# Two layers of grouped cross-attention and mixture-of-experts feed-forward, with gates

A Trainium2 kernel in raw Bass, and a series of changes to it. Each change is traced through the code, then its result is given.

Each layer runs cross-attention and then a mixture-of-experts feed-forward block. Every engine has its own instruction stream, and inside a block explicit semaphore waits alone order the streams and the DMAs. In attention, the sync queue places split keys and queries into `k_turned` and `q_turned`, with eight slots per tensor, and the PE, scalar and vector engines work on different heads at a time. In the feed-forward part, the PE computes a shared expert in four groups of 512 tokens and slips `table_sum` matmuls between those products; the sums multiply one-hots from the gpsimd queue (`slot_hot`) and the vector queue (`tile_hot`) to build a routing table in PSUM bank 4. The table then drives the gathers and accumulating scatters around the expert products of the routed part.

## The inputs

The reference program's inputs, by name, type and shape:

~~~text
x: float32 [4, 512, 512]
ctx_512: float32 [4, 512, 128]
g_xattn: float32 [2]
g_ffn: float32 [2]
L0_ffn_w_gate: float32 [512, 8]
L0_ffn_w_gate_up: float32 [8, 512, 512]
L0_ffn_w_down: float32 [8, 256, 512]
L0_ffn_w_sh_gate_up: float32 [512, 2048]
L0_ffn_w_sh_down: float32 [1024, 512]
L1_ffn_gate_w: float32 [512, 32]
L1_ffn_wg: float32 [32, 512, 192]
L1_ffn_wu: float32 [32, 512, 192]
L1_ffn_wd: float32 [32, 192, 512]
L1_ffn_sg: float32 [512, 384]
L1_ffn_su: float32 [512, 384]
L1_ffn_sd: float32 [384, 512]
~~~

## The kernel

This version passes the check below. Parts that the changes do not touch are left out, as marked.

~~~python
from contextlib import ExitStack
import concourse.bass as bass
from concourse import mybir
ALU = mybir.AluOpType
ACT = mybir.ActivationFunctionType
AX = mybir.AxisListType
F32 = mybir.dt.float32
F32R = mybir.dt.float32r
I32 = mybir.dt.int32
P = 128
B, S, H = 4, 512, 512
TOK = B * S
TT = TOK // P
TPB = S // P
QH, KVH = 32, 8
D = H // QH
G = QH // KVH
KVD = KVH * D
EPS = 1e-5
UNITS = B * KVH
RING = 8
LAG_MAX, LAG_NEG, LAG_EXP, LAG_OUT = 1, 2, 3, 4
SLOTS = TPB * G
PAIR = 2 * D
PLACES = 7
AHEAD = 4
TURN_NEG_AT, TURN_Q_AT, TURN_OUT_AT, SCALE_AT = 2, 5, 6, 14
COPY_OUT_AT, COPY_NEG_AT, COPY_Q_AT = 1, 3, 6
# ... lines 29 to 34 left out
RING_ORDER = [entry for k in range(KVH) for entry in ring_order(k)]
RING_BANK = {entry: i % 3 for i, entry in enumerate(RING_ORDER)}
RING_BANK[RING_ORDER[-1]] = 1
def make_attention(nc, layer, t):
    x = t["x"]
    with ExitStack() as ctx:
        def sb(name, shape, dt=F32):
            return ctx.enter_context(nc.sbuf_tensor(f"{name}_{layer}", shape, dt))
        def sem(name):
            return t["sem"]("attn_" + name)
        score_ps = ctx.enter_context(nc.psum_tensor(f"score_ps_{layer}", [P, 2, 2, S], F32))
        ring_ps = ctx.enter_context(nc.psum_tensor(f"ring_ps_{layer}", [P, 3, S], F32))
        out_ps = ctx.enter_context(nc.psum_tensor(f"out_ps_{layer}", [P, S], F32))
# ... lines 48 to 92 left out
        def batch_head(b, k, lag):
            return b + (k - lag) // KVH, (k - lag) % KVH
        def past(b, k, n):
            return not isinstance(b, int) or b * KVH + k >= n
# ... lines 97 to 100 left out
        def max_place(b, k, i):
            lag, n = LAG_MAX - (i + AHEAD) // SLOTS, (i + AHEAD) % SLOTS
            return lag, n, stage(b, k, lag)
        def ring(k, what, i=0):
            return ring_ps[:, RING_BANK[k, what, i], :]
        block = ctx.enter_context(nc.Block())
        @block.sync
        def _(sp):
            def load_x(b):
                sp.dma_start(x[:, b * TPB:(b + 1) * TPB, :],
                             t["x_rows"][b * S:(b + 1) * S, :].rearrange("(n p) d -> p n d", p=P)).then_inc(x_loaded[b], 16)
            load_x(0)
            sp.dma_start(ctx_T[:], t["ctx_T"]).then_inc(ctx_T_loaded, 16)
            for i, g in enumerate((t["g_xattn"], t["g_ffn"])):
                sp.dma_start(gate_raw[:, i:i + 1], g[layer:layer + 1].rearrange("(a n) -> a n", a=1).to_broadcast([P, 1])
                             ).then_inc(gate_loaded, 16)
            sp.dma_start(ctx_tok[:], t["ctx"].rearrange("b (n p) d -> p (b n) d", p=P)).then_inc(ctx_loaded, 16)
            for b in range(1, B):
                load_x(b)
            def place(b, k):
                if stage(b, k, 0) is None:
                    return
                sp.wait_ge(k_lo_made, b + 1)
                sp.nop(nofuse=True)
                sp.wait_ge(q_split, b * (KVH // 2) + (2 * (k // 4) + 2))
                sp.nop(nofuse=True)
                if past(b, k, RING):
                    sp.wait_ge(scored, b * (2 * TPB * KVH) + 2 * TPB * (k - RING + 1))
                    sp.nop(nofuse=True)
                if past(b, k, 2):
                    sp.wait_ge(placed[k % 2], b * (16 * PLACES * KVH // 2) + 16 * PLACES * (k // 2))
                    sp.nop(nofuse=True)
                half, rows = k // 4, slice((k % 4) * PAIR, (k % 4 + 1) * PAIR)
                for part, src in ((0, k_hi), (1, k_lo), (2, k_hi)):
                    sp.dma_start(k_turned[part:P:4, k, :].bitcast(F32), src[rows, half, bass.ds(b * S, S)].bitcast(F32)
                                 ).then_inc(placed[k % 2], 16)
                for part, src in ((0, q_hi), (1, q_hi), (2, q_lo)):
                    sp.dma_start(q_turned[part:P:4, k, :, :].bitcast(F32), src[rows, half, :, :].bitcast(F32)
                                 ).then_inc(placed[k % 2], 16)
                sp.dma_start(q_turned[3:P:4, k, :, :].bitcast(F32), no_max[:]).then_inc(placed[k % 2], 16)
            def place_max(b, k):
                if (u := stage(b, k, LAG_NEG)) is None:
                    return
                par, slot = (k - LAG_NEG) % 2, (k - LAG_NEG) % RING
                sp.wait_ge(max_copied, u + 1)
                for part in range(2):
                    sp.dma_start(q_turned[3 + 4 * part:P:64, slot, :, :].bitcast(F32),
                                 max_rows[part * G:(part + 1) * G, par, :].bitcast(F32)).then_inc(max_placed[par], 16)
            def step(b, k):
                place(b, k)
                place_max(b, k)
            sp.wait_ge(filled, 2)
            steps(sp, step)
        @block.gpsimd
        def _(pool):
            pool.memset(minus_half[:], -0.5).then_inc(pool_set, 1)
            pool.memset(no_max[:], 0.0).then_inc(filled, 1)
            pool.memset(k_turned[:].bitcast(F32), -1.0).then_inc(filled, 1)
            pool.memset(v_ones[:], 0.0).then_inc(pool_set, 1)
# ... lines 160 to 162 left out
            def root(b, n=0):
                tiles = slice(b * TPB, (b + 1) * TPB)
                pool.wait_ge(ln_var, n + b + 1)
                pool.tensor_tensor(out=rstd[:, tiles], in0=mean_var[:, tiles, 1], in1=minus_half[:, tiles], op=ALU.pow
                                   ).then_inc(ln_rstd, 1)
            def put_v(b, k):
                if (u := stage(b, k, LAG_MAX)) is None:
# ... lines 170 to 176 left out
            def split_max(b, k):
# ... lines 178 to 187 left out
                pool.tensor_tensor(out=max_parts[:, par, :, G:2 * G], in0=maxima[:, par, :, :],
                                   in1=max_parts[:, par, :, 0:G].bitcast(F32), op=ALU.subtract).then_inc(max_split, 1)
            def split_q(b, k):
                if (turn := turn_of(b, k)) is None:
# ... lines 192 to 194 left out
                if past(b, k, 5):
                    for par in range(2):
                        pool.wait_ge(placed[par], b * (16 * PLACES * KVH // 2) + 32 * PLACES * ((k + 3) // 4 - 1))
                        pool.nop(nofuse=True)
                pool.nop(nofuse=True)
                pool.tensor_copy(q_hi[:, half, pair, :], q_raw[:, pair, :]).then_inc(q_hi_made, 1)
                pool.wait_ge(q_hi_made, turn + 1)
                pool.nop(nofuse=True)
                pool.tensor_tensor(out=q_lo[:, half, pair, :], in0=q_raw[:, pair, :], in1=q_hi[:, half, pair, :].bitcast(F32),
                                   op=ALU.subtract).then_inc(q_split, 1)
            def add_x(b, k):
                if (u := stage(b, k, LAG_OUT)) is None:
# ... lines 207 to 232 left out
        def _(pe):
            ident, ident_r = t["ident"], t["ident_r"]
            def ring_bank_free(b, k, what, i=0):
                at = RING_ORDER.index((k, what, i))
                for back in range(1, len(RING_ORDER)):
# ... lines 238 to 253 left out
                    elif not isinstance(b0, int) or -3 <= b0 * KVH + k0 < UNITS:
                        return pe.wait_ge(q_copied, b0 * (KVH // 2) + (k0 + 3) // 2 + 1)
            def turn_q(b, k):
                if (turn := turn_of(b, k)) is None:
# ... lines 258 to 282 left out
            def head_rows(a):
                return slice(64 * a, 64 * a + 64)
# ... lines 285 to 343 left out
        def _(act):
            act.wait_ge(gate_loaded, 32)
            act.activation(gate[:], gate_raw[:], ACT.Tanh).then_inc(gate_ready, 1)
            act.wait_ge(ctx_T_loaded, 16)
            for b in range(B):
                act.activation(k_hi[:, :, b * S:(b + 1) * S], ctx_T[:, :, b * S:(b + 1) * S], ACT.Copy).then_inc(k_hi_made, 1)
            def copy_q(b, k):
                if (turn := turn_of(b, k)) is None:
                    return
                act.wait_ge(q_turns, turn + 1)
                if past(b, k, 1):
                    act.wait_ge(q_split, turn + (-1))
                act.activation(q_raw[:, (k + 3) // 2 % 2, :], ring(k, "q"), ACT.Copy).then_inc(q_copied, 1)
            def copy_max(b, k):
                if (u := stage(b, k, LAG_NEG)) is None:
                    return
                par = (k - LAG_NEG) % 2
                act.wait_ge(max_turned, u + 1)
                if past(b, k, LAG_NEG + 2):
                    act.wait_ge(max_placed[par], 16 * u + (0 if par == 0 else -16))
                act.activation(max_rows[:, par, :], ring(k, "neg")[0:2 * G, :], ACT.Copy).then_inc(max_copied, 1)
            def exp(b, k, c, pair):
                if (u := stage(b, k, LAG_EXP)) is None:
                    return
                act.wait_ge(scored, 2 * TPB * u + 2 * c + pair + 1)
                if past(b, k, LAG_EXP + 1) or c >= 2:
                    act.wait_ge(pv_done, TPB * u + (c - 1))
                act.activation(probs[:, c % 2, pair, :, :], score_ps[:, pair, :, :], ACT.Exp,
                               scale=float(D) ** -0.5).then_inc(exped, 1)
            def copy_out(b, k):
                if (u := stage(b, k, LAG_OUT)) is None:
                    return
                act.wait_ge(pv_done, TPB * u + TPB)
                if past(b, k, LAG_OUT + 1):
                    act.wait_ge(out_turned, u + 0)
                act.activation(out_rows[:], out_ps[:], ACT.Copy).then_inc(out_copied, 1)
            def step(b, k):
                for n in range(2 * TPB):
                    exp(b, k, n // 2, n % 2)
                    if n == COPY_OUT_AT:
                        copy_out(b, k)
                    if n == COPY_NEG_AT:
                        copy_max(b, k)
                    if n == COPY_Q_AT:
                        copy_q(b, k)
            copy_q(-1, 5)
            copy_q(-1, 7)
            steps(act, step)
        @block.vector
        def _(dve):
            def moments(b, n=0):
# ... lines 395 to 398 left out
                for i in tiles:
                    dve.bn_aggr(mean_var[:, i, :], stats[:, i, :]).then_inc(ln_stats, 1)
                dve.wait_ge(ln_stats, 2 * TPB * (n + b) + 2 * TPB)
                var = mean_var[:, b * TPB:(b + 1) * TPB, 1]
                dve.tensor_scalar(var, var, EPS, None, ALU.add).then_inc(ln_var, 1)
            def normalize(b, c):
                tile = slice(b * TPB + c, b * TPB + c + 1) if isinstance(b, int) else bass.ds(b * TPB + c, 1)
                dve.tensor_scalar(xh[:, c, :, :, :].rearrange("p a u e -> p u a e"),
                                  x[:, tile, :].rearrange("p t (u a e) -> p (t u) a e", u=KVH, a=2),
                                  mean_var[:, tile, 0:1].rearrange("p a o -> p (a o)"), rstd[:, tile],
                                  ALU.subtract, ALU.mult).then_inc(ln_done, 1)
            def next_batch(b, n):
                c, rest = divmod(n, 4)
                if rest:
                    return
                if c == 0:
                    dve.wait_ge(ln_rstd, B)
                    dve.wait_ge(q_turns, b * (KVH // 2) + KVH // 2)
                normalize(b + 1 if isinstance(b, int) else (b + 1) % B, c)
            def split_k(b):
# ... lines 419 to 423 left out
            moments(0)
            dve.wait_ge(ln_rstd, 1)
            for c in range(TPB):
                normalize(0, c)
            split_k(0)
            def take_max(b, k, i):
# ... lines 430 to 436 left out
                col = 2 * (h % 2) + h // 2
                dve.tensor_reduce(maxima[:, par, c, col:col + 1], ring(k, "max", i), AX.X, ALU.max).then_inc(max_taken, 1)
            def scale_out(b, k):
                if (u := stage(b, k, LAG_OUT)) is None:
# ... lines 441 to 449 left out
            def step(b, k):
# ... lines 451 to 454 left out
                if isinstance(b, int) and b == B and k >= 1:
                    dve.wait_ge(x_added, KVH * k)
                    moments(k - 1, B)
                for n in range(SLOTS):
# ... lines 459 to 465 left out
SCHED = P + 8
PRODUCTS = ((0, 0), (0, 1), (1, 0))
SOFT_SEMS = ("gathered_a", "gathered_b", "accumulated_a", "accumulated_b")
def make_ffn(nc, layer, t):
    x, gate = t["x"], t["gates"][:, 1:2]
    E, F, FS, K = t["E"], t["F"], t["FS"], t["K"]
    HC = H // P
    FC = FS // P
    FK = 2
    FW = F // FK
    NBK = 2
    ROWS = TOK + P
    PAIRS = TT * K
    HOTS = min(4, 2 * HC * F // 512)
    EVERY, DOWN = (4 * HC, 0) if layer == 0 else (3, TPB * FC)
    GU = 6 * HC * FC // EVERY
    TABLE_BANK = 4
    def hots_by(g, done, down=0):
        return (g - 1) * (GU + DOWN) + done // EVERY + down
    with ExitStack() as ctx:
        def sb(name, shape, dt=F32):
            return ctx.enter_context(nc.sbuf_tensor(f"{name}_f{layer}", shape, dt))
        def sem(name):
            return t["sem"]("ffn_" + name)
        def soft_sem(name):
            return t["soft_sems"][layer][name]
        def dram(name, shape, dt=F32):
            return nc.dram_tensor(f"{name}_f{layer}", shape, dt, kind="Internal").ap()
        bank = ctx.enter_context(nc.psum_tensor(f"bank_f{layer}", [P, 8, 512], F32))
# ... lines 495 to 498 left out
        with ExitStack() as first_use:
            xh = first_use.enter_context(nc.sbuf_tensor(f"xh_f{layer}", [P, 2, TPB, H], F32))
# ... lines 501 to 504 left out
        with ExitStack() as first_use:
            first_use.enter_context(nc.sbuf_tensor(f"w_gu_even_f{layer}", [P, HC, 2 * F], F32))
            slot_hot = first_use.enter_context(nc.sbuf_tensor(f"slot_hot_f{layer}", [P, HOTS, P], F32R))
            tile_hot = first_use.enter_context(nc.sbuf_tensor(f"tile_hot_f{layer}", [P, HOTS, 3, P], F32R))
# ... lines 509 to 534 left out
        with ExitStack() as first_use:
            def sb_first(name, shape):
                return first_use.enter_context(nc.sbuf_tensor(f"{name}_f{layer}", shape, F32))
# ... lines 538 to 541 left out
            w_sh_parts = first_use.enter_context(nc.sbuf_tensor(f"w_sh_parts_f{layer}", [P, 2, 2, HC, P], F32R))
# ... lines 543 to 569 left out
        def y0(c):
            return (y_tok if c < 2 else xg)[:, c % 2, :]
        ZEROED, CONSTS = 13, 21
        block = ctx.enter_context(nc.Block())
        @block.sync
        def _(sp):
            sp.dma_start(w_router[:], t["w_router"].rearrange("(c p) e -> p c e", p=P)).then_inc(router_in, 16)
            sp.wait_ge(const_set, ZEROED)
            sp.dma_start(xh_rows[TOK:ROWS, :], zero_tile[:]).then_inc(spare_stored, 16)
            sp.dma_start(acc_rows[TOK:ROWS, :], zero_tile[:]).then_inc(acc_set, 16)
            for b in range(B):
                sp.wait_ge(ln_done, TPB * b + TPB)
                sp.dma_start(xh_rows[b * S:(b + 1) * S, :].rearrange("(n p) d -> p n d", p=P), xh[:, b % 2, :, :]
                             ).then_inc(xh_stored[b % 2], 16)
                if b == 1:
                    sp.dma_start(w_sh_gate[:], t["w_sh_gate"].rearrange("(c p) f -> p c f", p=P)).then_inc(weights_in, 16)
                    sp.dma_start(w_sh_up[:], t["w_sh_up"].rearrange("(c p) f -> p c f", p=P)).then_inc(weights_in, 16)
                    sp.dma_start(w_sh_down[:], t["w_sh_down"].rearrange("(c p) h -> p c h", p=P)).then_inc(weights_in, 16)
            def load_expert(e, half):
                sp.dma_start(w_gu[:, half, :, 0:F], t["wg"](e).rearrange("a (c p) f -> p (a c) f", p=P)).then_inc(expert_w, 16)
                sp.dma_start(w_gu[:, half, :, F:2 * F], t["wu"](e).rearrange("a (c p) f -> p (a c) f", p=P)).then_inc(expert_w, 16)
                sp.dma_start(w_dn[:, half, :, :], t["wd"](e).rearrange("a (c p) h -> p (a c) h", p=FW)).then_inc(expert_w, 16)
            load_expert(0, 0)
            sp.wait_ge(sched_ready, 1)
            sp.dma_start(sched_dram, sched_i[:]).then_inc(sched_out, 16)
            sp.wait_ge(sched_out, 16)
            sp.dma_start(sched[0:1, 0:P, :].rearrange("a i c -> a (i c)"),
                         sched_dram.rearrange("(a i) c -> a (i c)", a=1)).then_inc(sched_in, 16)
            sp.wait_ge(y0_added, TPB)
            sp.dma_start(acc_rows[0:S, :].rearrange("(n p) d -> p n d", p=P), x[:, 0:TPB, :]).then_inc(acc_set, 16)
            for b in range(1, B):
                sp.wait_ge(y_read, TPB * b + TPB)
                sp.dma_start(acc_rows[b * S:(b + 1) * S, :].rearrange("(n p) d -> p n d", p=P),
                             x[:, b * TPB:(b + 1) * TPB, :]).then_inc(acc_set, 16)
            sp.wait_ge(expert_w, 48)
            sp.wait_ge(hot_used, PAIRS)
            load_expert(1, 1)
            with sp.Fori(1, E // 2) as pair:
                for half in range(2):
                    e = pair * 2 + half
                    sp.wait_ge(expert_w, 48 * e)
                    sp.nop(nofuse=True)
                    sp.wait_ge(gu_split, 2 * e - 2)
                    sp.nop(nofuse=True)
                    sp.wait_ge(dn_split, e - 1)
                    sp.nop(nofuse=True)
                    load_expert(e, half)
            turns = sp.value_load(turns_i[0:1, 0:1], min_val=4, max_val=64)
            sp.wait_ge(accumulated[0], turns * 16 + 16)
            sp.nop(nofuse=True)
            sp.wait_ge(accumulated[1], turns * 16)
            sp.nop(nofuse=True)
        @block.gpsimd
        def _(pool):
            pool.wait_ge(ln_var, 1)
            pool.tensor_tensor(out=rstd[:, TT - TPB:TT], in0=mean_var[:, TT - TPB:TT, 1], in1=minus_half[:, TT - TPB:TT],
                               op=ALU.pow).then_inc(ln_rstd, 1)
            pool.memset(zero_tile[:], 0.0).then_inc(const_set, 1)
            pool.iota(tile_i[:], pattern=[[0, 1]], base=0, channel_multiplier=1).then_inc(const_set, 1)
# ... lines 629 to 652 left out
            for f in range(FC):
                pool.wait_ge(silu_done, f + 1)
                pool.tensor_tensor(out=h_T[:, f, :], in0=silu_T[:, f % NBK, :], in1=h_T[:, f, :], op=ALU.mult
                                   ).then_inc(h_done, 1)
            def slot_one_hot(n):
                k, i = n // TT, n % TT
                if n >= HOTS:
                    pool.wait_ge(hot_used, n - HOTS + 1)
                pool.tensor_scalar(slot_hot[:, n % HOTS, :], count_f[:], slot_of[:, i, k:k + 1], None, ALU.is_equal
                                   ).then_inc(slot_hot_made, 1)
            def add_y0(c):
                pool.wait_ge(y_read, c + 1)
                pool.tensor_tensor(out=x[:, c, :], in0=x[:, c, :], in1=y0(c), op=ALU.add).then_inc(y0_added, 1)
# ... lines 666 to 674 left out
            for half in range(2):
                pool.wait_ge(xh_stored[half], 16 * (B // 2))
            def gather(i, half):
                pool.wait_ge(in_cols, i + 1)
                pool.nop(nofuse=True)
                pool.indirect_dma_start(xg[:, half, :], None, xh_rows,
                                        bass.IndirectOffsetOnAxis(ap=idx_in[:, half:half + 1], axis=0)
                                        ).then_inc(gathered[half], 16)
# ... lines 683 to 685 left out
            def scatter(i, half, others):
                pool.wait_ge(out_cols, i + 1)
                pool.wait_ge(ey_copied, i + 1)
                if others is not None:
                    pool.wait_ge(accumulated[1 - half], others)
                    pool.nop(nofuse=True)
                pool.indirect_dma_start(acc_rows, bass.IndirectOffsetOnAxis(ap=idx_out[:, half:half + 1], axis=0),
                                        y_tok[:, half, :], None, compute_op=ALU.add).then_inc(accumulated[half], 16)
            def step(i, half, others=None):
                if others is None:
                    others = others_landed(i - 2)
                pool.wait_ge(xg_turned, i + 3)
                gather(i + 4, half)
                scatter(i - 2, half, others)
            pool.wait_ge(sched_in, 16)
            turns = pool.value_load(turns_i[0:1, 0:1], min_val=4, max_val=64)
            for i in range(7):
                if i >= 2:
                    pool.wait_ge(xg_turned, i - 1)
                gather(i, i % 2)
            pool.wait_ge(acc_set, 16 * (B + 1))
            scatter(0, 0, None)
            step(3, 1, 16)
            step(4, 0, 16)
            with pool.Fori(2, turns) as turn:
# ... lines 711 to 718 left out
        def _(pe):
            ident = t["ident"]
            def turn_batch(b):
                for c in range(TPB):
                    pe.wait_ge(ln_done, TPB * b + c + 1)
                    if not isinstance(b, int) or TPB * b + c >= 2:
                        pe.wait_ge(xt_copied, TPB * b + (c - 1))
                    for d in range(HC):
                        mm = pe.transpose(bank[:, c % 2, d * P:(d + 1) * P],
                                          xh[:, b % 2, c, d * P:(d + 1) * P], ident[:])
                    mm.then_inc(xt_turned, 1)
            def logits_batch(b):
                pe.wait_ge(router_in, 16)
# ... lines 732 to 758 left out
            def rank():
# ... lines 760 to 763 left out
                mm.then_inc(ranked, 1)
            def table_sum(n):
                pe.wait_ge(slot_hot_made, n + 1)
                pe.wait_ge(tile_hot_made, n + 1)
                mm = pe.matmul(bank[:, TABLE_BANK, 0:3 * P], slot_hot[:, n % HOTS, :],
                               tile_hot[:, n % HOTS, :, :].rearrange("p c t -> p (c t)"),
                               start=(n == 0), stop=(n == PAIRS - 1))
                mm.then_inc(hot_used, 1)
            def shared_gu(g, f):
                n = g * FC + f
                if n >= NBK:
                    pe.wait_ge(h_done, n + (1 - NBK))
                for w, o in ((w_sh_gate, 0), (w_sh_up, 1)):
                    if g > 0:
                        pe.wait_ge(sx_split, g)
                        pe.wait_ge(sw_split, (n - FC) * 2 + o + 1)
                    for d in range(HC):
                        if g == 0:
                            mm = pe.matmul(bank[:, 2 * (n % NBK) + o, :], w[:, d, f * P:(f + 1) * P],
                                           xT[:, d, 0:S], start=(d == 0), stop=(d == HC - 1))
                            continue
                        for j, (w_part, x_part) in enumerate(PRODUCTS):
                            mm = pe.matmul(bank[:, 2 * (n % NBK) + o, :], w_sh_parts[:, o, w_part, d, :],
                                           x_parts[:, x_part, d, :], start=(d == 0 and j == 0),
                                           stop=(d == HC - 1 and j == 2))
                            done = ((f * 2 + o) * HC + d) * 3 + j + 1
                            if d == HC - 1 and j == 2 and o == 0:
                                mm.then_inc(gate_done, 1)
                            elif d == HC - 1 and j == 2:
                                mm.then_inc(gu_done, 1)
                            if done % EVERY == 0 and hots_by(g, done) <= PAIRS:
                                table_sum(hots_by(g, done) - 1)
                    if g == 0:
                        mm.then_inc(gate_done if o == 0 else gu_done, 1)
            def shared_group(g):
                for f in range(FC):
                    shared_gu(g, f)
                    if g == 0 and f == 0:
                        rank()
                pe.wait_ge(h_done, g * FC + FC)
                if g == 0:
                    pe.wait_ge(ranks_read, 2)
                for c in range(TPB):
                    if g > 0 or c >= 2:
                        pe.wait_ge(y_read, TPB * g + (c - 1))
                    for f in range(FC):
                        mm = pe.matmul(bank[:, 6 + c % 2, :], h_T[:, f, c * P:(c + 1) * P], w_sh_down[:, f, :],
                                       start=(f == 0), stop=(f == FC - 1))
                        if f == FC - 1:
                            mm.then_inc(y_done, 1)
                        if DOWN and g > 0 and hots_by(g, 6 * HC * FC, c * FC + f + 1) <= PAIRS:
                            table_sum(hots_by(g, 6 * HC * FC, c * FC + f + 1) - 1)
            for g in range(B):
                shared_group(g)
            pe.wait_ge(y_read, TT)
            def turn_x(i, half):
                if isinstance(i, int):
                    pe.wait_ge(gathered[half], 16 * (i // 2 + 1))
                else:
                    pe.wait_ge(gathered[half], 8 * i + (16 if half == 0 else 8))
                if not isinstance(i, int) or i >= 1:
                    pe.wait_ge(xg_copied, i + 0)
                for d in range(HC):
                    mm = pe.transpose(bank[:, 6, d * P:(d + 1) * P], xg[:, half, d * P:(d + 1) * P], ident[:])
                mm.then_inc(xg_turned, 1)
            def gate_up(i, half, e):
                pe.wait_ge(gu_split, 2 * e + 2)
# ... lines 831 to 841 left out
            def turn_h(i, half):
# ... lines 843 to 847 left out
                mm.then_inc(eh_turned, 1)
            def down(i, half, e, before=None):
                pe.wait_ge(eh_copied, i + 1)
                if before is not None:
# ... lines 852 to 863 left out
            def expert_of(i):
                return pe.value_load(sched[0:1, bass.ds(i, 1), 0:1].rearrange("a i c -> a (i c)"), min_val=0, max_val=E - 1)
            def last_tiles(n):
                return pe.value_load(turns_i[0:1, n:n + 1], min_val=6, max_val=127)
# ... lines 868 to 897 left out
        def _(act):
            def copy_batch(b):
                for c in range(TPB):
                    act.wait_ge(xt_turned, TPB * b + c + 1)
                    act.activation(xT[:, :, bass.ds(b * S + c * P, P)], bank[:, c % 2, :].rearrange("p (d m) -> p d m", d=HC),
                                   ACT.Copy).then_inc(xt_copied, 1)
# ... lines 904 to 931 left out
            def shared_w_hi(n):
                f = n % FC
                for o, w in ((0, w_sh_gate), (1, w_sh_up)):
                    act.wait_ge(gate_done if o == 0 else gu_done, n)
                    act.activation(w_sh_parts[:, o, 0, :, :], w[:, :, f * P:(f + 1) * P], ACT.Copy).then_inc(sw_hi, 1)
            def shared_silu(g, f):
                n = g * FC + f
                act.wait_ge(gu_done, n + 1)
                if n >= NBK:
                    act.wait_ge(h_done, n + (1 - NBK))
                if g == 0:
                    act.activation(h_T[:, f, :], bank[:, 2 * (n % NBK) + 1, :], ACT.Copy)
# ... lines 944 to 946 left out
            for half in range(2):
                act.wait_ge(xh_stored[half], 16 * (B // 2))
            shared_x_hi(1)
            shared_w_hi(FC)
            for c in range(TPB):
                act.wait_ge(y_done, c + 1)
                act.activation(y0(c), bank[:, 6 + c % 2, :], ACT.Copy, scale=gate[:, 0:1]).then_inc(y_read, 1)
            for n in range(FC, B * FC):
# ... lines 955 to 961 left out
            def split_of(i):
                return act.value_load(sched[0:1, bass.ds(i, 1), 1:2].rearrange("a i c -> a (i c)"), min_val=0, max_val=E - 1)
            def gu_hi(e, piece):
                act.wait_ge(expert_w, 48 * e + 48)
                par = e % 2 if isinstance(e, int) else act.snap(e % 2)
                rows = slice(piece * HC // 2, (piece + 1) * HC // 2)
                act.activation(w_gu_parts[:, bass.ds(par, 1), 0, rows, :].rearrange("p a d f -> p (a d f)"),
                               w_gu[:, bass.ds(par, 1), rows, :].rearrange("p a d f -> p (a d f)"), ACT.Copy
                               ).then_inc(gu_hi_done, 1)
            def dn_hi(e):
                par = e % 2 if isinstance(e, int) else act.snap(e % 2)
                act.activation(w_dn_parts[:, bass.ds(par, 1), 0, :, :].rearrange("p a f h -> p (a f h)"),
                               w_dn[:, bass.ds(par, 1), :, :].rearrange("p a f h -> p (a f h)"), ACT.Copy).then_inc(dn_hi_done, 1)
            def x_hi(i, half):
                act.wait_ge(xg_turned, i + 1)
                if not isinstance(i, int) or i >= 2:
                    act.wait_ge(egu_done, i + (-1))
# ... lines 979 to 992 left out
            def y_out(i, half, before=None):
                act.wait_ge(ey_done, i + 1)
                if before is not None:
                    act.wait_ge(accumulated[half], 8 * before)
                elif not isinstance(i, int) or i >= 2:
                    act.wait_ge(accumulated[half], 8 * i + (-8 * half))
                row, weight = (table_sb[:, bass.ds(i, 1), c:c + 1].rearrange("p a c -> p (a c)") for c in range(2))
                act.activation(idx_out[:, half:half + 1], row, ACT.Copy).then_inc(out_cols, 1)
                act.activation(y_tok[:, half, :], bank[:, 2 + half, :], ACT.Copy, scale=weight).then_inc(ey_copied, 1)
# ... lines 1002 to 1008 left out
                e = split_of(i)
                with act.If(e != 0):
                    gu_hi(e, 0)
                y_out(i - 2, half)
                with act.If(late != 0):
                    dn_hi(late)
            act.wait_ge(y_done, TT)
            gu_hi(0, 0)
            gu_hi(0, 1)
            dn_hi(0)
            act.wait_ge(sched_in, 16)
            turns = act.value_load(turns_i[0:1, 0:1], min_val=4, max_val=64)
            x_hi(0, 0)
            x_hi(1, 1)
            silu(0, 0)
            x_hi(2, 0)
# ... lines 1025 to 1037 left out
            last = act.value_load(turns_i[0:1, 1:2], min_val=7, max_val=127)
            h_hi(turns * 2, 0, last)
            y_out(turns * 2 - 1, 1, act.value_load(turns_i[0:1, 2:3], min_val=6, max_val=126))
            y_out(turns * 2, 0)
        @block.vector
        def _(dve):
            last = range(TT - TPB, TT)
            for i in last:
                dve.bn_stats(stats[:, i, :], x[:, i, :]).then_inc(ln_stats, 1)
            dve.wait_ge(ln_stats, TPB)
            for i in last:
                dve.bn_aggr(mean_var[:, i, :], stats[:, i, :]).then_inc(ln_stats, 1)
            dve.wait_ge(ln_stats, 2 * TPB)
            dve.tensor_scalar(mean_var[:, TT - TPB:TT, 1], mean_var[:, TT - TPB:TT, 1], EPS, None, ALU.add).then_inc(ln_var, 1)
            for i in range(TT):
                if i >= 2 * TPB:
                    dve.wait_ge(xt_turned, i - 2 * TPB + 1)
                    dve.wait_ge(xh_stored[i // TPB % 2], 16 * (i // (2 * TPB)))
                if i == TT - TPB:
                    dve.wait_ge(ln_rstd, 1)
                dve.tensor_scalar(xh[:, (i // TPB) % 2, i % TPB, :], x[:, i, :], mean_var[:, i, 0:1], rstd[:, i:i + 1],
                                  ALU.subtract, ALU.mult).then_inc(ln_done, 1)
            count = [0]
            def then(ins, signal=None, value=None):
                if signal is not None:
                    ins.then_inc(signal, 1)
                    dve.wait_ge(signal, value)
                    return
                count[0] += 1
                ins.then_inc(chain, 1)
                dve.wait_ge(chain, count[0])
            def over_e(a):
                return a[:, :, None].to_broadcast([P, TT, E])
            dve.wait_ge(const_set, CONSTS)
            if layer == 0:
                dve.wait_ge(logits_in, B)
                then(dve.tensor_reduce(stat1[:], logits[:], AX.X, ALU.max))
                dve.tensor_tensor(above[:], logits[:], over_e(stat1), ALU.subtract).then_inc(shifted, 1)
                dve.wait_ge(activated, 1)
                then(dve.tensor_reduce(stat1[:], prob[:], AX.X, ALU.add))
# ... lines 1078 to 1150 left out
            def over_t(a):
                return a[:, :, None].to_broadcast([P, E, TT])
# ... lines 1153 to 1169 left out
            dve.tensor_copy(sched_i[:, 0:2], sched_f[:]).then_inc(sched_ready, 1)
            def tile_one_hot(n):
                k, i = n // TT, n % TT
                if n >= HOTS:
                    dve.wait_ge(hot_used, n - HOTS + 1)
                dve.scalar_tensor_tensor(tile_hot[:, n % HOTS, :, :], count_f[:, None, :].to_broadcast([P, 3, P]),
                                         tile_of[:, i, k:k + 1],
                                         entry[:, i, k, :, None].bitcast(F32).to_broadcast([P, 3, P]),
                                         ALU.is_equal, ALU.mult).then_inc(tile_hot_made, 1)
            made, finished = [0], [False]
            def tile_one_hots(upto):
                for n in range(made[0], min(PAIRS, upto)):
                    tile_one_hot(n)
                made[0] = max(made[0], min(PAIRS, upto))
            def shared_x_lo(g):
                dve.wait_ge(sx_hi, g)
                dve.tensor_tensor(x_parts[:, 1, :, :], xT[:, :, g * S:(g + 1) * S], x_parts[:, 0, :, :].bitcast(F32),
                                  ALU.subtract).then_inc(sx_split, 1)
            def shared_w_lo(n, o):
                f = n % FC
                dve.wait_ge(sw_hi, 2 * (n - FC) + o + 1)
                dve.tensor_tensor(w_sh_parts[:, o, 1, :, :], (w_sh_up if o else w_sh_gate)[:, :, f * P:(f + 1) * P],
                                  w_sh_parts[:, o, 0, :, :].bitcast(F32), ALU.subtract).then_inc(sw_split, 1)
            def finish_table():
                dve.wait_ge(hot_used, PAIRS)
                part = tmp[:].rearrange("p t e -> p (t e)")[:, 0:P]
                then(dve.scalar_tensor_tensor(part, bank[:, TABLE_BANK, 0:P], 0.5, spare_f[:].to_broadcast([P, P]),
                                              ALU.is_lt, ALU.mult))
                then(dve.scalar_tensor_tensor(table_sb[:, 0:P, 0], bank[:, TABLE_BANK, 0:P], -1.0, part, ALU.add, ALU.add))
                then(dve.tensor_copy(table_sb[:, 0:P, 1], bank[:, TABLE_BANK, P:2 * P]))
                dve.tensor_tensor(table_sb[:, 0:P, 1], table_sb[:, 0:P, 1], bank[:, TABLE_BANK, 2 * P:3 * P], ALU.add
                                  ).then_inc(table_ready, 1)
            shared_x_lo(1)
            shared_w_lo(FC, 0)
            shared_w_lo(FC, 1)
            for n in range(FC, B * FC):
                g, f = n // FC, n % FC
                for o in range(2):
                    used = hots_by(g, (f * 2 + o + 1) * HC * 3)
                    tile_one_hots(used)
                    if f + 1 < FC:
                        shared_w_lo(n + 1, o)
                if f + 1 < FC:
                    tile_one_hots(used + HOTS // 2)
                dve.wait_ge(silu_done, n + 1)
                if f == 0:
                    dve.wait_ge(y_done, TPB * g)
                dve.tensor_tensor(h_T[:, f, :], silu_T[:, n % NBK, :], bank[:, 2 * (n % NBK) + 1, :], ALU.mult
                                  ).then_inc(h_done, 1)
                if not finished[0] and hots_by(g, (f + 1) * 6 * HC) >= PAIRS:
                    finished[0] = True
                    finish_table()
                if f + 1 < FC:
                    continue
                if g + 1 < B:
                    tile_one_hots(used + HOTS)
                    shared_x_lo(g + 1)
                for c in range(TPB):
                    if DOWN:
                        tile_one_hots(used + (c + 1) * FC)
                    if g + 1 < B and c < 2:
                        shared_w_lo(n + 1, c)
                    dve.wait_ge(y_done, TPB * g + c + 1)
                    if c == 0:
                        dve.wait_ge(y_read, TPB * g)
                    xc = x[:, g * TPB + c, :]
                    dve.scalar_tensor_tensor(xc, bank[:, 6 + c % 2, :], gate[:, 0:1], xc, ALU.mult, ALU.add).then_inc(y_read, 1)
                    if c + 1 == TPB and g + 1 < B:
                        tile_one_hots(used + DOWN + HOTS // 2)
            def split_of(i):
                return dve.value_load(sched[0:1, bass.ds(i, 1), 1:2].rearrange("a i c -> a (i c)"), min_val=0, max_val=E - 1)
            def gu_lo(e, piece):
                dve.wait_ge(gu_hi_done, 2 * e + (piece + 1))
                par = e % 2 if isinstance(e, int) else dve.snap(e % 2)
                rows = slice(piece * HC // 2, (piece + 1) * HC // 2)
                parts = w_gu_parts[:, bass.ds(par, 1), :, rows, :].rearrange("p a s d f -> p (a s) (d f)")
                dve.tensor_tensor(parts[:, 1, :], w_gu[:, bass.ds(par, 1), rows, :].rearrange("p a d f -> p (a d f)"),
                                  parts[:, 0, :].bitcast(F32), ALU.subtract).then_inc(gu_split, 1)
            def dn_lo(e):
                dve.wait_ge(dn_hi_done, e + 1)
                par = e % 2 if isinstance(e, int) else dve.snap(e % 2)
                parts = w_dn_parts[:, bass.ds(par, 1), :, :, :].rearrange("p a s f h -> p (a s) (f h)")
                dve.tensor_tensor(parts[:, 1, :], w_dn[:, bass.ds(par, 1), :, :].rearrange("p a f h -> p (a f h)"),
                                  parts[:, 0, :].bitcast(F32), ALU.subtract).then_inc(dn_split, 1)
            def rows_in(i, half):
                dve.tensor_copy(idx_in[:, half:half + 1], table_sb[:, bass.ds(i, 1), 0:1].rearrange("p a c -> p (a c)")
# ... lines 1256 to 1311 left out
INPUTS = ["x", "ctx_512", "g_xattn", "g_ffn",
          "L0_ffn_w_gate", "L0_ffn_w_gate_up", "L0_ffn_w_down", "L0_ffn_w_sh_gate_up", "L0_ffn_w_sh_down",
          "L1_ffn_gate_w", "L1_ffn_wg", "L1_ffn_wu", "L1_ffn_wd", "L1_ffn_sg", "L1_ffn_su", "L1_ffn_sd"]
def build_program(nc, arg, out):
    with ExitStack() as ctx:
        x = ctx.enter_context(nc.sbuf_tensor("x_res", [P, TT, H], F32))
        ident = ctx.enter_context(nc.sbuf_tensor("ident", [P, P], F32))
        ident_r = ctx.enter_context(nc.sbuf_tensor("ident_r", [P, P], F32R))
        gates = ctx.enter_context(nc.sbuf_tensor("gates", [P, 2], F32))
        stats = ctx.enter_context(nc.sbuf_tensor("stats", [P, TT, 6], F32))
        mean_var = ctx.enter_context(nc.sbuf_tensor("mean_var", [P, TT, 2], F32))
        rstd = ctx.enter_context(nc.sbuf_tensor("rstd", [P, TT], F32))
        minus_half = ctx.enter_context(nc.sbuf_tensor("minus_half", [P, TT], F32))
        ident_made = ctx.enter_context(nc.semaphore("ident_made"))
        soft_sems = [{name: ctx.enter_context(nc.semaphore(f"{name}_{layer}")) for name in SOFT_SEMS}
                     for layer in range(2)]
        sems = {}
        def sem(name):
            if name not in sems:
                sems[name] = ctx.enter_context(nc.semaphore(name))
# ... lines 1332 to 1334 left out
            def _(pool):
                pool.memset(ident[:], 0.0).then_inc(ident_made, 1)
                pool.wait_ge(ident_made, 1)
                pool.affine_select(out=ident[:], in_=ident[:], compare_op=ALU.not_equal, fill=1.0, base=0,
                                   pattern=[[-1, P]], channel_multiplier=1).then_inc(ident_made, 1)
            @block.vector
            def _(dve):
                dve.wait_ge(ident_made, 2)
                dve.tensor_copy(ident_r[:], ident[:]).then_inc(ident_made, 1)
# ... lines 1344 to 1365 left out
def kernel(**inputs):
# ... lines 1367 to 1374 left out
    for name, value in laid_out.items():
        a = np.ascontiguousarray(value)
        arrays[f"in_{name}"] = a
        arg[name] = nc.dram_tensor(f"in_{name}", a.shape, mybir.dt.from_np(a.dtype), kind="ExternalInput").ap()
    out = nc.dram_tensor("out_x", (TOK + P, H), F32, kind="ExternalOutput").ap()
# ... lines 1380 to 1383 left out
~~~

## The check

Each version is built for the chip and then run in the instruction-level simulator with its race detector on. The run must end, and the outputs must be finite and agree with the reference within bounds. A version can fail by a data race (a PSUM bank conflict among them), a semaphore race, a deadlock, NaN or inf, wrong values, a read of memory that it has not written, or a refusal by the build. The simulator fills memory that was never written with NaN and refuses most reads of bytes that still belong to an earlier tile.

## Change 1, to the kernel above

~~~diff
--- before.py
+++ after.py
@@ -477,11 +477,8 @@
     ROWS = TOK + P
     PAIRS = TT * K
     HOTS = min(4, 2 * HC * F // 512)
-    EVERY, DOWN = (4 * HC, 0) if layer == 0 else (3, TPB * FC)
-    GU = 6 * HC * FC // EVERY
+    EVERY = max(2, 6 * HC * FC * (B - 1) // PAIRS // 2)
     TABLE_BANK = 4
-    def hots_by(g, done, down=0):
-        return (g - 1) * (GU + DOWN) + done // EVERY + down
     with ExitStack() as ctx:
         def sb(name, shape, dt=F32):
             return ctx.enter_context(nc.sbuf_tensor(f"{name}_f{layer}", shape, dt))
@@ -786,13 +783,13 @@
                             mm = pe.matmul(bank[:, 2 * (n % NBK) + o, :], w_sh_parts[:, o, w_part, d, :],
                                            x_parts[:, x_part, d, :], start=(d == 0 and j == 0),
                                            stop=(d == HC - 1 and j == 2))
-                            done = ((f * 2 + o) * HC + d) * 3 + j + 1
+                            done = (((n - FC) * 2 + o) * HC + d) * 3 + j
                             if d == HC - 1 and j == 2 and o == 0:
                                 mm.then_inc(gate_done, 1)
                             elif d == HC - 1 and j == 2:
                                 mm.then_inc(gu_done, 1)
-                            if done % EVERY == 0 and hots_by(g, done) <= PAIRS:
-                                table_sum(hots_by(g, done) - 1)
+                            if (done + 1) % EVERY == 0 and done // EVERY < PAIRS:
+                                table_sum(done // EVERY)
                     if g == 0:
                         mm.then_inc(gate_done if o == 0 else gu_done, 1)
             def shared_group(g):
@@ -809,10 +806,7 @@
                     for f in range(FC):
                         mm = pe.matmul(bank[:, 6 + c % 2, :], h_T[:, f, c * P:(c + 1) * P], w_sh_down[:, f, :],
                                        start=(f == 0), stop=(f == FC - 1))
-                        if f == FC - 1:
-                            mm.then_inc(y_done, 1)
-                        if DOWN and g > 0 and hots_by(g, 6 * HC * FC, c * FC + f + 1) <= PAIRS:
-                            table_sum(hots_by(g, 6 * HC * FC, c * FC + f + 1) - 1)
+                    mm.then_inc(y_done, 1)
             for g in range(B):
                 shared_group(g)
             pe.wait_ge(y_read, TT)
@@ -1176,11 +1170,9 @@
                                          tile_of[:, i, k:k + 1],
                                          entry[:, i, k, :, None].bitcast(F32).to_broadcast([P, 3, P]),
                                          ALU.is_equal, ALU.mult).then_inc(tile_hot_made, 1)
-            made, finished = [0], [False]
-            def tile_one_hots(upto):
-                for n in range(made[0], min(PAIRS, upto)):
-                    tile_one_hot(n)
-                made[0] = max(made[0], min(PAIRS, upto))
+            def hots_of(n, o):
+                first = ((n - FC) * 2 + o) * 3 * HC
+                return range(min(PAIRS, first // EVERY), min(PAIRS, (first + 3 * HC) // EVERY))
             def shared_x_lo(g):
                 dve.wait_ge(sx_hi, g)
                 dve.tensor_tensor(x_parts[:, 1, :, :], xT[:, :, g * S:(g + 1) * S], x_parts[:, 0, :, :].bitcast(F32),
@@ -1205,37 +1197,29 @@
             for n in range(FC, B * FC):
                 g, f = n // FC, n % FC
                 for o in range(2):
-                    used = hots_by(g, (f * 2 + o + 1) * HC * 3)
-                    tile_one_hots(used)
+                    for pair in hots_of(n, o):
+                        tile_one_hot(pair)
                     if f + 1 < FC:
                         shared_w_lo(n + 1, o)
-                if f + 1 < FC:
-                    tile_one_hots(used + HOTS // 2)
                 dve.wait_ge(silu_done, n + 1)
                 if f == 0:
                     dve.wait_ge(y_done, TPB * g)
                 dve.tensor_tensor(h_T[:, f, :], silu_T[:, n % NBK, :], bank[:, 2 * (n % NBK) + 1, :], ALU.mult
                                   ).then_inc(h_done, 1)
-                if not finished[0] and hots_by(g, (f + 1) * 6 * HC) >= PAIRS:
-                    finished[0] = True
+                if PAIRS - 1 in hots_of(n, 0) or PAIRS - 1 in hots_of(n, 1):
                     finish_table()
                 if f + 1 < FC:
                     continue
                 if g + 1 < B:
-                    tile_one_hots(used + HOTS)
                     shared_x_lo(g + 1)
+                    shared_w_lo(n + 1, 0)
+                    shared_w_lo(n + 1, 1)
                 for c in range(TPB):
-                    if DOWN:
-                        tile_one_hots(used + (c + 1) * FC)
-                    if g + 1 < B and c < 2:
-                        shared_w_lo(n + 1, c)
                     dve.wait_ge(y_done, TPB * g + c + 1)
                     if c == 0:
                         dve.wait_ge(y_read, TPB * g)
                     xc = x[:, g * TPB + c, :]
                     dve.scalar_tensor_tensor(xc, bank[:, 6 + c % 2, :], gate[:, 0:1], xc, ALU.mult, ALU.add).then_inc(y_read, 1)
-                    if c + 1 == TPB and g + 1 < B:
-                        tile_one_hots(used + DOWN + HOTS // 2)
             def split_of(i):
                 return dve.value_load(sched[0:1, bass.ds(i, 1), 1:2].rearrange("a i c -> a (i c)"), min_val=0, max_val=E - 1)
             def gu_lo(e, piece):
~~~

The table sums are spread over the gate and up products alone, counted across groups, and `hots_of` replaces `hots_by` and the early one-hots on the vector queue. Two things are to be checked: whether `table_sum` and `hots_of` assign the same pairs to each product block and reach `PAIRS` in both layers, and whether no wait on `hot_used` or `tile_hot_made` closes a cycle.

Block `(n, o)` has 3 * HC = 12 products, and `done` runs from `first` to `first + 11`. A sum follows where `done + 1` is a multiple of `EVERY`, so its indices run from `first // EVERY` up to, not including, `(first + 12) // EVERY`, capped at `PAIRS`. `hots_of` returns that range. Neighbouring ranges abut, so each index comes once and in order.

There are 72 * FC products. Where the formula gives 2 or more, they hold at least twice `PAIRS` sums; where `max` raises it to 2, they hold 36 * FC. The kernel above fits `PAIRS` into 3 * (8 + 4) * FC = 36 * FC sums in layer 1 and at most 4.5 * FC in layer 0. Both layers reach `PAIRS`.

The vector queue makes `hots_of(n, o)` before `shared_w_lo(n + 1, o)`, whose `sw_hi` needs that block's `gate_done` or `gu_done`. A one-hot waits only for the sum `HOTS` earlier. The `h_done`, `sx_split` and `sw_split` that block `n` needs were signalled before. `finish_table` follows the one-hot of `PAIRS - 1`. The down products carry no sums, so no cycle closes.

Verdict: it passes the check.

Result: the version passed the check.

## Change 2, to the kernel above

~~~diff
--- before.py
+++ after.py
@@ -1222,13 +1222,10 @@
                 if f + 1 < FC:
                     continue
                 if g + 1 < B:
-                    tile_one_hots(used + HOTS)
                     shared_x_lo(g + 1)
+                    shared_w_lo(n + 1, 0)
+                    shared_w_lo(n + 1, 1)
                 for c in range(TPB):
-                    if DOWN:
-                        tile_one_hots(used + (c + 1) * FC)
-                    if g + 1 < B and c < 2:
-                        shared_w_lo(n + 1, c)
                     dve.wait_ge(y_done, TPB * g + c + 1)
                     if c == 0:
                         dve.wait_ge(y_read, TPB * g)
~~~

The vector queue no longer makes one-hots ahead of or between the down products of a group, and both `shared_w_lo` calls for the next group move before that loop. Two things are to be checked: whether each `tile_hot` that `table_sum` needs among the down products is made before the vector queue waits on a later `y_done`, and whether `w_sh_parts` is free at the moved calls.

In layer 1 `EVERY` is 3 and `DOWN` is `TPB * FC`. The PE takes 24 * FC // 3 = 8 * FC sums within a group's gate and up products, and then one after each down product. In group 1 the vector queue's last call before the down loop is `tile_one_hots(used)` with `used` at 8 * FC, so `tile_hot_made` stops there.

`DOWN` serves a `PAIRS` above 8 * FC, so after the down product `c = 0`, `f = 0` the PE calls `table_sum(8 * FC)`, which waits for `tile_hot_made` at 8 * FC + 1. The only call left in this group, `tile_one_hots(used + DOWN + HOTS // 2)`, runs at `c = 3`, behind the vector queue's waits for `y_done` at 5, 6, 7 and 8. The PE, held in that sum, never issues the remaining products of `c = 0`, so `y_done` cannot reach 5. The PE waits for the vector queue's one-hot, and the vector queue waits for the PE's down product.

`w_sh_parts` does not decide: `shared_w_lo(n + 1, o)` waits on `sw_hi`, and `shared_w_hi` waits on `gate_done` or `gu_done` at `n + 1`, both signalled before the down products. Layer 1 deadlocks.

Verdict: it deadlocks.

Result: the version deadlocked.

~~~text
DeadlockException: Deadlock detected!
simulate(): machine quiescent with 25 timeline(s) still parked — deadlock:
  core 0 I-14714: parked on SemWait { wait: SyncWait { sync_type: semaphore, id: 184, ant_name: Some("ffn_y_read"), wait_mode: sem_ge_imm, wait_value: Some(8), wait_reg: None }, receive_overhead_ns: 0 }
  core 0 I-14887: parked on SemWait { wait: SyncWait { sync_type: semaphore, id: 178, ant_name: Some("ffn_hot_used"), wait_mode: sem_ge_imm, wait_value: Some(25), wait_reg: None }, receive_overhead_ns: 35 }
  core 0 I-14889: parked on DeviceAcquire { device: Engine { engine: Pool, component: WAIT_STAGE }, role: OTHER, parts: DeviceParts { mask: 65535, mode: 0 } }
  core 0 I-14891: parked on DeviceAcquire { device: Engine { engine: Pool, component: WAIT_STAGE }, role: OTHER, parts: DeviceParts { mask: 65535, mode: 0 } }
[cut]
~~~

## Change 3, to the kernel above

~~~diff
--- before.py
+++ after.py
@@ -786,7 +786,7 @@
                             mm = pe.matmul(bank[:, 2 * (n % NBK) + o, :], w_sh_parts[:, o, w_part, d, :],
                                            x_parts[:, x_part, d, :], start=(d == 0 and j == 0),
                                            stop=(d == HC - 1 and j == 2))
-                            done = ((f * 2 + o) * HC + d) * 3 + j + 1
+                            done = (((n - FC) * 2 + o) * HC + d) * 3 + j
                             if d == HC - 1 and j == 2 and o == 0:
                                 mm.then_inc(gate_done, 1)
                             elif d == HC - 1 and j == 2:
~~~

In `shared_gu`, `done` becomes a zero-based count over all groups from the second on, in place of a one-based count within the group. Two things are to be checked: whether `hots_by(g, done) - 1` gives `table_sum` each index from 0 to `PAIRS - 1` once and in order, and whether the one-hots that the vector queue has made match the sums at each point.

In group 1 `n - FC` equals `f`, so at the first gate product, with `f`, `o`, `d` and `j` all 0, `done` is 0. `done % EVERY` is 0 and `hots_by(1, 0)` is 0, which is not above `PAIRS`. The PE therefore calls `table_sum(-1)`. Indices begin at -1 and not at 0. From group 2 on, `done` already holds the 24 * FC products of group 1 while `hots_by` adds `GU + DOWN` again, so indices are skipped as well.

`table_sum(-1)` waits for `slot_hot_made` and `tile_hot_made` at 0, which always holds, and then reads `slot_hot[:, n % HOTS, :]`, that is slot `HOTS - 1`. The gpsimd queue writes that slot in `slot_one_hot(HOTS - 1)`, without a wait on `hot_used`, and signals it by raising `slot_hot_made` to `HOTS`. The other waits of `shared_gu` above this product, on `h_done`, `sx_split` and `sw_split`, count other work. Engines are ordered by semaphores alone, so the PE's read races with that write in layer 0. The skipped indices lie a whole group later, so the race is met first.

Verdict: it fails with a data race.

Result: the version failed with a data race.

~~~text
RaceCondition: Single-core race (core 0)
READ(slot_hot_f0) without proper synchronization with prior op WRITE(slot_hot_f0) which is Pool instruction #219, but this READ is only synchronized with Pool instructions through #215.
Prior Instruction I-5085 :  PL TensorScalarPtr out=[dt.float32r@slot_hot_f0_set+384:[[512, 128], [1, 128]]] in=[dt.float32@count_f_f0_set:[[128, 128], [1, 128]], dt.float32@slot_of_f0_set+6:[[32, 128], [1, 1]]] op0=AluOpType.is_equal reverse0=False op1=AluOpType.bypass reverse1=False apply_transpose=False is_tensor_scalar_addr=False is_scalar_tensor_tensor=False is_tensor_tensor_scan=False negate_second_output=False  update:S[ffn_slot_hot_made]++1
[cut]
~~~
